# A change to a kernel

A Trainium2 kernel in raw Bass. Each change is traced through the code before it is run; then its result is given, and at the end why.

## The inputs

From the reference program:

~~~python
kernel_name = 'mk_adj_resnorm_d4_adj_r2_22e05a'
~~~

The reference program's inputs, by name, type and shape:

~~~text
x: float32 [4096, 128]
adj: float32 [4096, 4096]
L0_gnn_W_self: float32 [128, 128]
L0_gnn_W_neigh: float32 [128, 128]
L1_gnn_kernel: float32 [128, 128]
L1_gnn_bias: float32 [128]
L2_gnn_W1: float32 [128, 128]
L2_gnn_b1: float32 [128]
L2_gnn_W2: float32 [128, 128]
L2_gnn_b2: float32 [128]
L3_gnn_W: float32 [128, 128]
L3_gnn_b: float32 [128]
~~~

## The kernel

This version passes the check below. Lines that stand in the diff are not repeated here, as marked.

~~~python
import concourse.bass as bass
from concourse import mybir
from contextlib import ExitStack
def kernel_body(
    nc: bass.Bass,
    adj_tiles: bass.AP,
    x_blocks: bass.AP,
    x_t: bass.AP,
    W_self: bass.AP,
    W_neigh: bass.AP,
    L1_kernel: bass.AP,
    L1_bias: bass.AP,
    W1: bass.AP,
    b1: bass.AP,
    W2: bass.AP,
    b2: bass.AP,
    L3_W: bass.AP,
    L3_b: bass.AP,
    out: bass.AP,
):
    fp32 = mybir.dt.float32
    fp32r = mybir.dt.float32r
    ALU = mybir.AluOpType
    ACT = mybir.ActivationFunctionType
    P = 128
    D = x_t.shape[0]
    N = x_t.shape[1]
    CHUNKS, TILES = adj_tiles.shape[0], adj_tiles.shape[1]
    CW = N // CHUNKS
    BPC = CW // P
    BPT = 2
# ... lines 32 to 93 stand in the diff
            return ctx.enter_context(nc.sbuf_tensor(name, shape, dt))
        def pb(name, shape):
            return ctx.enter_context(nc.psum_tensor(name, shape, fp32))
        def sem(name):
            return ctx.enter_context(nc.semaphore(name))
# ... lines 99 to 109 stand in the diff
        w_l1 = sb("w_l1", [P, D])
        w_1 = sb("w_1", [P, D])
        w_2 = sb("w_2", [P, D])
        w_3 = sb("w_3", [P, D])
        b_l1 = sb("b_l1", [P, D])
        b_1 = sb("b_1", [P, D])
        b_2 = sb("b_2", [P, D])
        b_3 = sb("b_3", [P, D])
        ident = sb("ident", [P, P])
        ones = sb("ones", [P, 1])
        minus_half = sb("minus_half", [P, BPC])
        xt = sb("xt", [P, CW])
        t_agg = sb("t_agg", [P, 2, CW])
        t_y = sb("t_y", [P, 2, CW])
# ... lines 124 to 138 stand in the diff
                   (b_2[:], b2.rearrange("d o -> (d o)").partition_broadcast(P)),
                   (b_3[:], L3_b.partition_broadcast(P))]
        W_OF = [w_neigh, w_l1, w_1, w_2, w_3, w_3]
        B_OF = [None, b_l1, b_1, b_2, b_3, b_3]
        x_loaded = [sem(f"x_loaded{k}") for k in range(CHUNKS)]
        raw_loaded = [sem(f"raw_loaded{s}") for s in range(RAW)]
        w_loaded = sem("w_loaded")
        xt_loaded = sem("xt_loaded")
        stored = sem("stored")
        ident_zeroed = sem("ident_zeroed")
        ident_ready = sem("ident_ready")
        ones_ready = sem("ones_ready")
        half_ready = sem("half_ready")
        w_res_ready = sem("w_res_ready")
        hi_ready = sem("hi_ready")
        lo_ready = sem("lo_ready")
        f_done = sem("f_done")
        e_done = sem("e_done")
        deg_step = sem("deg_step")
# ... lines 158 to 166 stand in the diff
        res_ready = sem("res_ready")
        zb_ready = sem("zb_ready")
        silu_ready = sem("silu_ready")
        y_ready = sem("y_ready")
        stats_ready = sem("stats_ready")
        moments_ready = sem("moments_ready")
# ... lines 173 to 179 stand in the diff
        block = ctx.enter_context(nc.Block())
        def cols(t, c):
            return t[:, c * CW:(c + 1) * CW]
        def op_cols(t, p, c):
            return t[:, p % 2, c * CW:(c + 1) * CW]
        def op_block(t, p, j):
# ... lines 186 to 197 stand in the diff
            g = SPLIT_STEP[s]
            if g in EARLY_NO:
                eng.wait_ge(e_done, EARLY_NO[g] + 1)
            else:
# ... lines 202 to 242 stand in the diff
                for b in range(BPT):
                    j = k * BPC + h * BPT + b
                    a_hi = adj_hi[:, s % SPLIT, b * CW:(b + 1) * CW]
                    nc.tensor.matmul(bank, op_block(op_hi, p, j), a_hi, start=first and b == 0, stop=False)
                    nc.tensor.matmul(bank, op_block(op_lo, p, j), a_hi, start=False, stop=False)
# ... lines 248 to 426 stand in the diff
                        wait_split_used(act, s - SPLIT)
                    nc.scalar.copy(adj_hi[:, s % SPLIT, :], raw[:, g % RAW, :]).then_inc(hi_ready, 1)
            act.wait_ge(stored, 16 * CHUNKS)
        @block.vector
        def _(dve):
            def split_x(k):
# ... lines 433 to 527 stand in the diff
                        nc.vector.tensor_tensor(lo, cols(x_rows, c), hi, ALU.subtract).then_inc(op_ready, 1)
                    if p == 2:
                        nc.vector.scalar_tensor_tensor(out=lo, in0=y, scalar=0.0, in1=hi, op0=ALU.max,
                                                       op1=ALU.subtract).then_inc(op_ready, 1)
# ... lines 532 to 558 stand in the diff
            pool.wait_ge(ident_zeroed, 1)
            nc.gpsimd.affine_select(out=ident[:], in_=ident[:], compare_op=ALU.not_equal, fill=1.0, base=0,
                                    pattern=[[-1, P]], channel_multiplier=1).then_inc(ident_ready, 1)
            nc.gpsimd.memset(ones[:], 1.0).then_inc(ones_ready, 1)
# ... lines 563 to 570 stand in the diff
    import concourse.bacc as _bacc
    from concourse import mybir as _mybir
    from concourse.bass_utils import run_bass_kernel_spmd as _run
    P, CW, BPT = 128, 512, 2
    x, adj = _np.asarray(x), _np.asarray(adj)
    n, d = x.shape
    tiles = adj.T.reshape(n // (BPT * P), BPT, P, n // CW, CW).transpose(3, 0, 2, 1, 4)
    arrays = {
        "adj_tiles": tiles.reshape(n // CW, n // (BPT * P), P, BPT * CW),
        "x_blocks": x.reshape(n // P, P, d).transpose(1, 0, 2).reshape(P, n * d // P),
        "x_t": x.T,
        "W_self": L0_gnn_W_self, "W_neigh": L0_gnn_W_neigh, "L1_kernel": L1_gnn_kernel,
        "L1_bias": _np.asarray(L1_gnn_bias).reshape(d, 1), "W1": L2_gnn_W1,
        "b1": _np.asarray(L2_gnn_b1).reshape(d, 1), "W2": L2_gnn_W2, "b2": _np.asarray(L2_gnn_b2).reshape(d, 1),
        "L3_W": L3_gnn_W, "L3_b": _np.asarray(L3_gnn_b),
    }
    arrays = {name: _np.ascontiguousarray(a) for name, a in arrays.items()}
    nc = _bacc.Bacc("TRN2", target_bir_lowering=False, num_devices=1)
    args = [nc.dram_tensor(name, a.shape, _mybir.dt.from_np(a.dtype), kind="ExternalInput").ap()
            for name, a in arrays.items()]
    args.append(nc.dram_tensor("out", (n, d), _mybir.dt.float32, kind="ExternalOutput").ap())
    kernel_body(nc, *args)
    r = _run(nc, [arrays], core_ids=[0])
    return r.results[0]["out"]
~~~

## The check

Each version is built for the chip and then run in the instruction-level simulator with its race detector on. The run must end, and the outputs must be finite and agree with the reference within bounds. A version can fail by a data race, a semaphore race, a deadlock, NaN or inf, wrong values, a read of memory that it has not written, or a refusal by the build. The simulator fills memory that was never written with NaN and refuses most reads of bytes that still belong to an earlier tile. The race detector takes semaphore waits and drains, with what follows from them, as order. Queue order serves between TensorE's matmuls and transposes, except in the row-tile case below; on another engine it does not order a compute instruction's write after an earlier compute instruction's read, whatever the distance. It also counts as data races, when nothing orders them, two engines on one PSUM bank and 32-partition quadrant, reads included; two matmuls from different row tiles of one tiling mode into one bank and quadrant; and two Pool instructions in which different Q7 cores both read or both write the same 16 partitions, the cores being counted from each operand's start partition. A wait on an engine's compute instruction covers its earlier compute instructions. Most reads of SBUF or PSUM bytes last written under another tensor's name are refused, padding included.

## Change 1, to the kernel above

~~~diff
--- before.py
+++ after.py
@@ -32,62 +32,83 @@
     TW = BPT * CW
     PASSES = 6
     LAST = PASSES - 1
-    RAW = 7
-    SPLIT = 7
-    F_BANKS = 4
+    RAW = 8
+    SPLIT = 8
+    BANKS = 6
     EPS = 1e-5
     NORM = [0, 1, 3, 5]
     FIRST_ORDER = (
-        [(i, q, False) for i in range(3) for q in range(8)]
-        + [(3, 3, False), (3, 4, False), (3, 0, True), (3, 5, False), (3, 1, True), (3, 6, False), (3, 2, True),
-           (3, 7, False)]
-        + [(4, 4, False), (4, 0, True), (4, 5, False), (4, 1, True), (4, 6, False), (4, 2, True), (4, 7, False),
-           (4, 3, True)]
-        + [(5, 5, False), (5, 0, True), (5, 1, True), (5, 6, False), (5, 2, True), (5, 3, True), (5, 7, False),
-           (5, 4, True)]
-        + [(6, 6, False), (6, 0, True), (6, 1, True), (6, 2, True), (6, 7, False), (6, 3, True), (6, 4, True),
-           (6, 5, True)]
-        + [(7, 7, False)] + [(7, q, True) for q in range(7)]
+        [(0, i, q, False) for q in range(8) for i in (0, 1)]
+        + [(0, 2, q, False) for q in range(8)]
+        + [(0, 3, 3, False), (0, 3, 4, False), (0, 3, 5, False), (0, 3, 0, True), (0, 3, 6, False), (0, 3, 1, True),
+           (0, 3, 7, False), (0, 3, 2, True)]
+        + [(0, 4, 4, False), (0, 4, 0, True), (0, 4, 5, False), (0, 4, 1, True), (0, 4, 6, False), (0, 4, 2, True),
+           (0, 4, 7, False), (0, 4, 3, True)]
+        + [(0, 5, 5, False), (0, 5, 0, True), (0, 5, 1, True), (0, 5, 6, False), (0, 5, 2, True), (0, 5, 3, True),
+           (0, 5, 7, False), (0, 5, 4, True)]
+        + [(0, 6, 6, False), (0, 6, 0, True), (0, 6, 1, True), (0, 6, 2, True), (0, 6, 7, False), (0, 6, 3, True),
+           (0, 6, 4, True), (0, 6, 5, True)]
+        + [(0, 7, 7, False), (0, 7, 0, True), (0, 7, 1, True), (1, 2, 2, False), (0, 7, 2, True), (0, 7, 3, True),
+           (1, 3, 3, False), (0, 7, 4, True), (0, 7, 5, True), (1, 4, 4, False), (0, 7, 6, True)]
     )
     NEXT_ORDER = (
-        [(1, 1, False), (2, 1, False), (2, 2, False), (3, 3, False), (0, 0, False), (1, 0, False), (4, 4, False),
-         (2, 0, False), (5, 5, False), (5, 6, False)]
-        + [(3, q, True) for q in range(3)] + [(5, 7, False)]
-        + [(4, q, True) for q in range(4)] + [(6, 6, False)]
-        + [(5, q, True) for q in range(5)] + [(6, 7, False)]
-        + [(6, q, True) for q in range(6)] + [(7, 7, False)]
-        + [(7, q, True) for q in range(7)]
+        [(0, 1, 1, False), (0, 2, 1, False), (0, 5, 5, False), (0, 5, 6, False), (0, 5, 7, False)]
+        + [(0, 0, 0, False), (0, 6, 6, False), (0, 1, 0, False), (0, 6, 7, False), (0, 2, 0, False), (0, 7, 7, False)]
+        + [(0, i, q, True) for i in range(3, 7) for q in range(i)]
+        + [(0, 7, 0, True), (0, 7, 1, True), (1, 2, 2, False), (0, 7, 2, True), (0, 7, 3, True), (1, 3, 3, False),
+           (0, 7, 4, True), (0, 7, 5, True), (1, 4, 4, False), (0, 7, 6, True)]
     )
-    def order(p):
-        if p == 0:
-            return FIRST_ORDER
-        return [(i, q, e and p < LAST) for i, q, e in NEXT_ORDER]
     def chunk(p, i):
         return i if p % 2 == 0 else CHUNKS - 1 - i
-    STEPS = [(p, i, q, h, e, p == 0 and not e) for p in range(PASSES) for i, q, e in order(p) for h in range(2)]
+    STEPS = [(s + ahead, chunk(s + ahead, i), chunk(s + ahead, q), h, early and s < LAST, s == 0 and not early
+              and ahead == 0)
+             for s in range(PASSES) for ahead, i, q, early in (FIRST_ORDER if s == 0 else NEXT_ORDER)
+             if s + ahead < PASSES for h in range(2)]
     TOTAL = len(STEPS)
-    FINISHED_AT = {}
-    BEGUN_AT = {}
-    EARLY_FROM = {}
-    EARLY_TO = {}
+    BEGUN = {}
+    ENDED = {}
     SPLIT_NO = {}
     EARLY_NO = {}
-    for g, (p, i, q, h, e, whole) in enumerate(STEPS):
-        n = p * CHUNKS + i
-        FINISHED_AT[n] = g
-        BEGUN_AT.setdefault(n, g)
-        if e:
-            EARLY_TO[n] = g
-            EARLY_FROM.setdefault(n, g)
-            EARLY_NO[g] = len(EARLY_NO)
+    DEG_NO = {}
+    BANK = {}
+    BEFORE = {}
+    FINISH = []
+    last_of = {}
+    for g, (p, r, k, h, e, whole) in enumerate(STEPS):
+        last_of[p, r] = g
+    free = [(b, None) for b in range(BANKS)]
+    for g, (p, r, k, h, e, whole) in enumerate(STEPS):
+        if p == 0:
+            DEG_NO[g] = len(DEG_NO)
         if not whole:
             SPLIT_NO[g] = len(SPLIT_NO)
+        if e:
+            EARLY_NO[g] = len(EARLY_NO)
+        for key in [(p, r)] + [(p + 1, r)] * e:
+            if key not in BANK:
+                BANK[key], BEFORE[key] = free.pop(0)
+                BEGUN[key] = (g, key[0] - p)
+            if last_of[key] == g:
+                ENDED[key] = g
+                free.append((BANK[key], key))
+                FINISH.append(key)
+    FINISH_NO = {key: m for m, key in enumerate(FINISH)}
     SPLIT_STEP = list(SPLIT_NO)
-    EARLY_CHUNKS = list(EARLY_TO)
-    CHUNK_STEPS = 2 * CHUNKS
-    def has_part(n):
-        p, i = n // CHUNKS, n % CHUNKS
-        return p > 0 and (p - 1) * CHUNKS + CHUNKS - 1 - i in EARLY_TO
+    DEG_LAST = {r: [g for g in DEG_NO if STEPS[g][1] == r][-1] for r in range(CHUNKS)}
+    RESIDUAL_FROM = max(g for g in DEG_NO) + 1
+    DEG_FIRST = {r: [g for g in DEG_NO if STEPS[g][1] == r][0] for r in range(CHUNKS)}
+    DEG_ROWS_AT = 1
+    Z_AT = 3
+    SUM_AT = 8
+    RDEG_AT = 8
+    BIAS_AT = 9
+    SILU_AT = 10
+    NORM_AT = 11
+    OP_HI_AT = 12
+    OP_AT = 13
+    TAIL = 14
+    X_SPLIT_AT = 34
+    ROWS_STEP = [6, 14] + [ENDED[0, r - 1] + 11 for r in range(2, CHUNKS)]
     ctx = ExitStack()
     with ctx:
         def sb(name, shape, dt=fp32):
@@ -99,11 +120,10 @@
         op_hi = sb("op_hi", [P, 2, N], fp32r)
         op_lo = sb("op_lo", [P, 2, N], fp32r)
         x_rows = sb("x_rows", [P, N])
-        part = sb("part", [P, N])
         raw = sb("raw", [P, RAW, TW])
         adj_hi = sb("adj_hi", [P, SPLIT, TW], fp32r)
         adj_lo = sb("adj_lo", [P, SPLIT, TW], fp32r)
-        deg_part = sb("deg_part", [P, TW])
+        deg_part = sb("deg_part", [P, 2, TW])
         deg_sum = sb("deg_sum", [P, CW])
         w_res = sb("w_res", [P, D])
         w_neigh = sb("w_neigh", [P, D])
@@ -124,15 +144,13 @@
         t_x = sb("t_x", [P, CW])
         t_aux = sb("t_aux", [P, CW])
         rdeg = sb("rdeg", [P, BPC])
-        stats = sb("stats", [P, BPC, 6])
-        moments = sb("moments", [P, BPC, 2])
-        var_eps = sb("var_eps", [P, BPC])
-        rstd = sb("rstd", [P, BPC])
-        shift = sb("shift", [P, BPC])
-        f_acc = pb("f_acc", [P, F_BANKS, CW])
-        e_acc = pb("e_acc", [P, CW])
+        stats = sb("stats", [P, 2, BPC, 6])
+        moments = sb("moments", [P, 2, BPC, 2])
+        var_eps = sb("var_eps", [P, 2, BPC])
+        rstd = sb("rstd", [P, 2, BPC])
+        shift = sb("shift", [P, 2, BPC])
+        acc = pb("acc", [P, BANKS, CW])
         z_rows = pb("z_rows", [P, 2, CW])
-        p_deg = pb("p_deg", [P, CW])
         WEIGHTS = [(w_res[:], W_self), (w_neigh[:], W_neigh), (w_l1[:], L1_kernel), (w_1[:], W1), (w_2[:], W2),
                    (w_3[:], L3_W), (b_l1[:], L1_bias.rearrange("d o -> (d o)").partition_broadcast(P)),
                    (b_1[:], b1.rearrange("d o -> (d o)").partition_broadcast(P)),
@@ -158,9 +176,8 @@
         deg_ready = sem("deg_ready")
         rows_done = sem("rows_done")
         rows_out = sem("rows_out")
-        agg0_out = sem("agg0_out")
         agg_out = sem("agg_out")
-        part_out = sem("part_out")
+        deg_rows_done = sem("deg_rows_done")
         z_done = sem("z_done")
         deg_clip = sem("deg_clip")
         rdeg_ready = sem("rdeg_ready")
@@ -173,7 +190,7 @@
         var_ready = sem("var_ready")
         rstd_ready = sem("rstd_ready")
         shift_ready = sem("shift_ready")
-        norm0_ready = sem("norm0_ready")
+        edge_norm_ready = sem("edge_norm_ready")
         norm_ready = sem("norm_ready")
         op_hi_ready = sem("op_hi_ready")
         op_ready = sem("op_ready")
@@ -186,12 +203,10 @@
             return t[:, p % 2, j * P:(j + 1) * P]
         def rows4(t):
             return t.rearrange("p (b d) -> p b d", b=BPC)
-        def norm_no(n):
-            return NORM.index(n // CHUNKS) * CHUNKS + n % CHUNKS
+        def norm_no(m):
+            return NORM.index(m // CHUNKS) * CHUNKS + m % CHUNKS
         def op_no(p, k):
-            return p * CHUNKS + (k if p == 0 else chunk(p - 1, k))
-        def early_wait(n):
-            return EARLY_NO[EARLY_TO[n]] + 1
+            return k if p == 0 else CHUNKS + FINISH_NO[p - 1, k]
         def wait_raw(eng, g):
             eng.wait_ge(raw_loaded[g % RAW], 16 * (g // RAW + 1))
         def wait_split_used(eng, s):
@@ -202,41 +217,40 @@
                 eng.wait_ge(f_done, g + 1)
         @block.sync
         def _(sp):
-            for g, (p, i, q, h, e, whole) in enumerate(STEPS):
+            def load_x(k):
+                sp.dma_start(cols(x_rows, k), cols(x_blocks, k)).then_inc(x_loaded[k], 16)
+            for g, (p, r, k, h, e, whole) in enumerate(STEPS):
+                if g % 4 == 0 and g // 4 < CHUNKS:
+                    load_x(g // 4)
                 if g >= RAW:
                     before = g - RAW
                     if STEPS[before][5]:
                         sp.wait_ge(f_done, before + 1)
                     else:
                         sp.wait_ge(lo_ready, SPLIT_NO[before] + 1)
-                    if STEPS[before][0] == 0:
-                        sp.wait_ge(deg_step, before + 1)
-                sp.dma_start(raw[:, g % RAW, :], adj_tiles[chunk(p, i), 2 * chunk(p, q) + h]).then_inc(
-                    raw_loaded[g % RAW], 16)
+                    if before in DEG_NO:
+                        sp.wait_ge(deg_step, DEG_NO[before] + 1)
+                sp.dma_start(raw[:, g % RAW, :], adj_tiles[r, 2 * k + h]).then_inc(raw_loaded[g % RAW], 16)
         @block.tensor
         def _(pe):
-            def finish(g, p, i, q, h, whole):
-                n = p * CHUNKS + i
-                bank = f_acc[:, i % F_BANKS, :]
-                first = BEGUN_AT[n] == g
-                last_step = FINISHED_AT[n] == g
-                if first and n >= F_BANKS:
-                    before = n - F_BANKS
-                    if before < CHUNKS:
-                        pe.wait_ge(agg0_out, before + 1)
-                    else:
-                        pe.wait_ge(agg_out, before - CHUNKS + 1)
-                k = chunk(p, q)
-                if whole:
-                    pe.wait_ge(x_loaded[k], 16)
-                    wait_raw(pe, g)
-                    for b in range(BPT):
-                        j = k * BPC + h * BPT + b
-                        last = nc.tensor.matmul(bank, x_rows[:, j * P:(j + 1) * P],
-                                                raw[:, g % RAW, b * CW:(b + 1) * CW],
-                                                start=first and b == 0, stop=last_step and b == BPT - 1)
-                    last.then_inc(f_done, 1)
-                    return
+            def begin(key, g):
+                first = BEGUN[key][0] == g
+                if first and BEFORE[key] is not None:
+                    pe.wait_ge(agg_out, FINISH_NO[BEFORE[key]] + 1)
+                return first
+            def whole_step(g, p, r, k, h):
+                first, ends = begin((p, r), g), ENDED[p, r] == g
+                bank = acc[:, BANK[p, r], :]
+                pe.wait_ge(x_loaded[k], 16)
+                wait_raw(pe, g)
+                for b in range(BPT):
+                    j = k * BPC + h * BPT + b
+                    last = nc.tensor.matmul(bank, x_rows[:, j * P:(j + 1) * P], raw[:, g % RAW, b * CW:(b + 1) * CW],
+                                            start=first and b == 0, stop=ends and b == BPT - 1)
+                last.then_inc(f_done, 1)
+            def split_step(g, p, r, k, h, done):
+                first, ends = begin((p, r), g), ENDED[p, r] == g
+                bank = acc[:, BANK[p, r], :]
                 s = SPLIT_NO[g]
                 pe.wait_ge(op_ready, op_no(p, k) + 1)
                 pe.wait_ge(hi_ready, s + 1)
@@ -248,179 +262,141 @@
                 pe.wait_ge(lo_ready, s + 1)
                 for b in range(BPT):
                     j = k * BPC + h * BPT + b
-                    last = nc.tensor.matmul(bank, op_block(op_hi, p, j),
-                                            adj_lo[:, s % SPLIT, b * CW:(b + 1) * CW],
-                                            start=False, stop=last_step and b == BPT - 1)
-                last.then_inc(f_done, 1)
-            def early(g, p, i, q, h):
-                n = p * CHUNKS + i
-                s = SPLIT_NO[g]
-                first = EARLY_FROM[n] == g
-                if first and EARLY_CHUNKS.index(n) > 0:
-                    pe.wait_ge(part_out, EARLY_CHUNKS.index(n))
-                k = chunk(p, q)
-                pe.wait_ge(op_ready, op_no(p + 1, k) + 1)
-                for b in range(BPT):
-                    j = k * BPC + h * BPT + b
-                    a_hi = adj_hi[:, s % SPLIT, b * CW:(b + 1) * CW]
-                    a_lo = adj_lo[:, s % SPLIT, b * CW:(b + 1) * CW]
-                    nc.tensor.matmul(e_acc[:], op_block(op_hi, p + 1, j), a_hi, start=first and b == 0, stop=False)
-                    nc.tensor.matmul(e_acc[:], op_block(op_lo, p + 1, j), a_hi, start=False, stop=False)
-                    last = nc.tensor.matmul(e_acc[:], op_block(op_hi, p + 1, j), a_lo, start=False,
-                                            stop=EARLY_TO[n] == g and b == BPT - 1)
-                last.then_inc(e_done, 1)
-            def rows_of_x(c):
+                    last = nc.tensor.matmul(bank, op_block(op_hi, p, j), adj_lo[:, s % SPLIT, b * CW:(b + 1) * CW],
+                                            start=False, stop=ends and b == BPT - 1)
+                last.then_inc(done, 1)
+            def rows_of_x(m):
                 pe.wait_ge(w_res_ready, 1)
-                pe.wait_ge(xt_loaded, 16 * (c + 1))
-                if c > 0:
-                    pe.wait_ge(rows_out, c)
+                pe.wait_ge(xt_loaded, 16 * (m + 1))
+                if m > 0:
+                    pe.wait_ge(rows_out, m)
                 for b in range(BPC):
                     last = nc.tensor.matmul(z_rows[:, 1, b * D:(b + 1) * D], xt[:, b * P:(b + 1) * P], w_res[:],
                                             start=True, stop=True)
                 last.then_inc(rows_done, 1)
-            def times_weight(n):
-                p = n // CHUNKS
+            def degrees(m):
+                pe.wait_ge(deg_ready, m + 1)
+                if m > 0:
+                    pe.wait_ge(y_ready, BPC * m)
+                for b in range(BPC):
+                    last = nc.tensor.matmul(z_rows[:, 0, b:b + 1], deg_sum[:, b * P:(b + 1) * P], ones[:], start=True,
+                                            stop=True)
+                last.then_inc(deg_rows_done, 1)
+            def times_weight(m):
+                p = FINISH[m][0]
+                pe.wait_ge(agg_out, m + 1)
+                bank = z_rows[:, 0 if p == 0 else m % 2, :]
                 if p == 0:
-                    pe.wait_ge(deg_ready, n + 1)
-                    pe.wait_ge(agg0_out, n + 1)
-                    if n > 0:
-                        pe.wait_ge(y_ready, BPC * n)
-                    for b in range(BPC):
-                        nc.tensor.matmul(p_deg[:, b:b + 1], deg_sum[:, b * P:(b + 1) * P], ones[:], start=True,
-                                         stop=True)
-                    bank = z_rows[:, 0, :]
+                    pe.wait_ge(deg_clip, m + 1)
+                elif m == CHUNKS:
+                    pe.wait_ge(y_ready, BPC * CHUNKS)
+                elif m == CHUNKS + 1:
+                    pe.wait_ge(rows_out, CHUNKS)
                 else:
-                    pe.wait_ge(agg_out, n - CHUNKS + 1)
-                    if n == CHUNKS:
-                        pe.wait_ge(y_ready, BPC * CHUNKS)
-                    elif n == CHUNKS + 1:
-                        pe.wait_ge(rows_out, CHUNKS)
-                    else:
-                        pe.wait_ge(zb_ready, n - CHUNKS - 1)
-                    bank = z_rows[:, n % 2, :]
+                    pe.wait_ge(zb_ready, m - CHUNKS - 1)
                 for b in range(BPC):
-                    last = nc.tensor.matmul(bank[:, b * D:(b + 1) * D], t_agg[:, n % 2, b * P:(b + 1) * P],
+                    last = nc.tensor.matmul(bank[:, b * D:(b + 1) * D], t_agg[:, m % 2, b * P:(b + 1) * P],
                                             W_OF[p][:], start=True, stop=True)
                 last.then_inc(z_done, 1)
-            due = None
-            g = 0
-            for p in range(PASSES):
-                for v, (i, q, e) in enumerate(order(p)):
-                    for h in range(2):
-                        finish(g + h, p, i, q, h, STEPS[g + h][5])
-                    if due is not None:
-                        times_weight(due)
-                        due = None
-                    if p == 0 and v == 2:
+            for g in range(0, TOTAL + 2 * Z_AT, 2):
+                for m, key in enumerate(FINISH):
+                    if g < TOTAL + 2 and key[0] == 0 and g - ENDED[key] == DEG_ROWS_AT:
+                        degrees(m)
+                    if g - ENDED[key] == Z_AT:
+                        times_weight(m)
+                if g in ROWS_STEP:
+                    if g == ROWS_STEP[0]:
                         pe.wait_ge(ones_ready, 1)
                         pe.wait_ge(w_loaded, 16 * len(WEIGHTS))
-                    if p == 0 and v % CHUNKS == 3:
-                        rows_of_x(v // CHUNKS)
-                    if FINISHED_AT[p * CHUNKS + i] == g + 1:
-                        due = p * CHUNKS + i
-                    if e:
-                        for h in range(2):
-                            early(g + h, p, i, q, h)
-                        if due is not None:
-                            times_weight(due)
-                            due = None
-                    g += 2
-            times_weight(due)
-        AGG0_AT = 6
-        PART_AT = 6
-        OP_HI_AT = 10
-        AGG_AT = 5
-        BIAS_AT = 7
-        NORM_AT = 8
-        OP_AT = 9
-        TAIL = 12
+                    rows_of_x(ROWS_STEP.index(g))
+                if g >= TOTAL:
+                    continue
+                for v in (g, g + 1):
+                    p, r, k, h, e, whole = STEPS[v]
+                    if whole:
+                        whole_step(v, p, r, k, h)
+                    else:
+                        split_step(v, p, r, k, h, f_done)
+                if e:
+                    for v in (g, g + 1):
+                        split_step(v, p + 1, r, k, STEPS[v][3], e_done)
         @block.scalar
         def _(act):
             def split_x(k):
                 act.wait_ge(x_loaded[k], 16)
                 nc.scalar.copy(op_cols(op_hi, 0, k), cols(x_rows, k)).then_inc(op_hi_ready, 1)
-            def after(n, at):
-                p, c = n // CHUNKS, chunk(n // CHUNKS, n % CHUNKS)
-                if p == 4 and at == BIAS_AT + 1:
-                    act.wait_ge(zb_ready, n - CHUNKS + 1)
-                    if n > 4 * CHUNKS:
-                        act.wait_ge(op_ready, n + CHUNKS)
-                    nc.scalar.activation(t_x[:], t_y[:, n % 2, :], ACT.Silu).then_inc(silu_ready, 1)
-                if p == LAST and at == BIAS_AT + 1:
-                    act.wait_ge(zb_ready, n - CHUNKS + 1)
-                    if n > LAST * CHUNKS:
-                        act.wait_ge(y_ready, BPC * CHUNKS + n - 3 * CHUNKS)
-                    nc.scalar.activation(t_aux[:], t_y[:, n % 2, :], ACT.Silu).then_inc(silu_ready, 1)
-                if p == 0 and at == OP_HI_AT:
-                    act.wait_ge(shift_ready, n + 1)
-                    if n > 0:
-                        act.wait_ge(op_ready, CHUNKS + n)
+            def sum_out(m):
+                key = FINISH[m]
+                act.wait_ge(f_done, ENDED[key] + 1)
+                if m > 1:
+                    act.wait_ge(z_done, m - 1)
+                nc.scalar.copy(t_agg[:, m % 2, :], acc[:, BANK[key], :]).then_inc(agg_out, 1)
+            def self_rows(m):
+                act.wait_ge(rows_done, m + 1)
+                if m > 0:
+                    act.wait_ge(y_ready, BPC * m)
+                nc.scalar.copy(t_aux[:], z_rows[:, 1, :]).then_inc(rows_out, 1)
+                if m + 1 < CHUNKS:
+                    xt_load(m + 1)
+            def after(m, at):
+                p, c = FINISH[m]
+                if at == SUM_AT:
+                    sum_out(m)
+                if p == 0 and at == SUM_AT:
+                    self_rows(m)
+                if p == 4 and at == SILU_AT:
+                    act.wait_ge(zb_ready, m - CHUNKS + 1)
+                    if m > 4 * CHUNKS:
+                        act.wait_ge(op_ready, m + CHUNKS)
+                    nc.scalar.activation(t_x[:], t_y[:, m % 2, :], ACT.Silu).then_inc(silu_ready, 1)
+                if p == LAST and at == SILU_AT:
+                    act.wait_ge(zb_ready, m - CHUNKS + 1)
+                    if m > LAST * CHUNKS:
+                        act.wait_ge(y_ready, BPC * CHUNKS + m - 3 * CHUNKS)
+                    nc.scalar.activation(t_aux[:], t_y[:, m % 2, :], ACT.Silu).then_inc(silu_ready, 1)
+                if p in (0, LAST) and at == OP_HI_AT:
+                    act.wait_ge(shift_ready, norm_no(m) % (2 * CHUNKS) + 1)
+                    if p == 0 and m > 0:
+                        act.wait_ge(op_ready, CHUNKS + m)
+                    if m > LAST * CHUNKS:
+                        act.wait_ge(stored, 16 * (m - LAST * CHUNKS))
                     for b in range(BPC):
                         blk = slice(b * D, (b + 1) * D)
-                        nc.scalar.activation(t_x[:, blk], t_y[:, n % 2, blk], ACT.Identity, bias=shift[:, b:b + 1],
-                                             scale=rstd[:, b:b + 1]).then_inc(norm0_ready, 1)
+                        nc.scalar.activation(t_x[:, blk], t_y[:, m % 2, blk], ACT.Identity, bias=shift[:, m % 2, b:b + 1],
+                                             scale=rstd[:, m % 2, b:b + 1]).then_inc(edge_norm_ready, 1)
                 if p < LAST and at == OP_HI_AT:
                     dst = op_cols(op_hi, p + 1, c)
                     if p == 0:
-                        act.wait_ge(norm0_ready, BPC * (n + 1))
+                        act.wait_ge(edge_norm_ready, BPC * (m + 1))
                         nc.scalar.copy(dst, t_x[:]).then_inc(op_hi_ready, 1)
                     if p in (1, 3):
-                        act.wait_ge(norm_ready, BPC * (norm_no(n) - CHUNKS + 1))
+                        act.wait_ge(norm_ready, BPC * (m % CHUNKS + 1 + (CHUNKS if p == 3 else 0)))
                         nc.scalar.copy(dst, cols(x_rows, c)).then_inc(op_hi_ready, 1)
                     if p == 2:
-                        act.wait_ge(zb_ready, n - CHUNKS + 1)
-                        nc.scalar.activation(dst, t_y[:, n % 2, :], ACT.Relu).then_inc(op_hi_ready, 1)
+                        act.wait_ge(zb_ready, m - CHUNKS + 1)
+                        nc.scalar.activation(dst, t_y[:, m % 2, :], ACT.Relu).then_inc(op_hi_ready, 1)
                     if p == 4:
-                        act.wait_ge(silu_ready, n - 4 * CHUNKS + 1)
+                        act.wait_ge(silu_ready, m - 4 * CHUNKS + 1)
                         nc.scalar.copy(dst, t_x[:]).then_inc(op_hi_ready, 1)
                 if p == LAST and at == OP_HI_AT:
-                    act.wait_ge(norm_ready, BPC * (norm_no(n) - CHUNKS + 1))
+                    act.wait_ge(edge_norm_ready, BPC * (m - 4 * CHUNKS + 1))
                     act.dma_start(out[c * CW:(c + 1) * CW, :].rearrange("(b p) d -> p b d", p=P),
                                   rows4(t_x[:])).then_inc(stored, 16)
-            def sum_out(n):
-                act.wait_ge(f_done, FINISHED_AT[n] + 1)
-                if n > 1:
-                    act.wait_ge(z_done, n - 1)
-                nc.scalar.copy(t_agg[:, n % 2, :], f_acc[:, n % F_BANKS, :]).then_inc(agg0_out, 1)
-            def part_sum(n):
-                p, c = n // CHUNKS, chunk(n // CHUNKS, n % CHUNKS)
-                act.wait_ge(e_done, early_wait(n))
-                if has_part(n):
-                    act.wait_ge(agg_out, n - CHUNKS + 1)
-                nc.scalar.copy(cols(part, c), e_acc[:]).then_inc(part_out, 1)
-            def xt_load(c):
-                if c > 0:
-                    act.wait_ge(rows_done, c)
-                act.dma_start(xt[:], cols(x_t, c)).then_inc(xt_loaded, 16)
-            act.dma_start(cols(x_rows, 0), cols(x_blocks, 0)).then_inc(x_loaded[0], 16)
-            act.dma_start(cols(x_rows, 1), cols(x_blocks, 1)).then_inc(x_loaded[1], 16)
+            def xt_load(m):
+                if m > 0:
+                    act.wait_ge(rows_done, m)
+                act.dma_start(xt[:], cols(x_t, FINISH[m][1])).then_inc(xt_loaded, 16)
+            for dst, src in WEIGHTS[:2]:
+                act.dma_start(dst, src).then_inc(w_loaded, 16)
             xt_load(0)
-            for dst, src in WEIGHTS:
+            for dst, src in WEIGHTS[2:]:
                 act.dma_start(dst, src).then_inc(w_loaded, 16)
-            for k in range(2, CHUNKS):
-                act.dma_start(cols(x_rows, k), cols(x_blocks, k)).then_inc(x_loaded[k], 16)
             for g in range(TOTAL + TAIL):
-                for n in range(CHUNKS):
-                    if g - FINISHED_AT[n] == AGG0_AT:
-                        sum_out(n)
-                for n in range(PASSES * CHUNKS):
-                    after(n, g - FINISHED_AT[n])
-                for n in EARLY_CHUNKS:
-                    if g - EARLY_TO[n] == PART_AT:
-                        part_sum(n)
-                if g >= TOTAL:
-                    continue
-                p, i, q, h, e, whole = STEPS[g]
-                if p == 0 and i == 1 and h == 0:
-                    split_x(g // 2 - CHUNKS)
-                if p == 0 and g % CHUNK_STEPS == 10:
-                    act.wait_ge(rows_done, i + 1)
-                    if i > 0:
-                        act.wait_ge(y_ready, BPC * i)
-                    nc.scalar.copy(t_aux[:], z_rows[:, 1, :]).then_inc(rows_out, 1)
-                    if i + 1 < CHUNKS:
-                        xt_load(i + 1)
-                if not whole:
+                for m, key in enumerate(FINISH):
+                    after(m, g - ENDED[key])
+                if g % 2 == 0 and 0 <= g - X_SPLIT_AT < 2 * CHUNKS:
+                    split_x((g - X_SPLIT_AT) // 2)
+                if g in SPLIT_NO:
                     s = SPLIT_NO[g]
                     wait_raw(act, g)
                     if s >= SPLIT:
@@ -433,95 +409,84 @@
                 dve.wait_ge(op_hi_ready, k + 1)
                 nc.vector.tensor_tensor(op_cols(op_lo, 0, k), cols(x_rows, k), op_cols(op_hi, 0, k).bitcast(fp32),
                                         ALU.subtract).then_inc(op_ready, 1)
-            def degree(g, i):
+            def degree(g, r):
                 wait_raw(dve, g)
                 src = raw[:, g % RAW, :]
-                if g % CHUNK_STEPS == 0:
-                    if i > 0:
-                        dve.wait_ge(deg_ready, i)
-                    nc.vector.tensor_copy(deg_part[:], src).then_inc(deg_step, 1)
+                sums = deg_part[:, r % 2, :]
+                if g == DEG_FIRST[r]:
+                    if r > 1:
+                        dve.wait_ge(deg_ready, r - 1)
+                    nc.vector.tensor_copy(sums, src).then_inc(deg_step, 1)
                 else:
-                    dve.wait_ge(deg_step, g)
-                    nc.vector.tensor_tensor(deg_part[:], deg_part[:], src, ALU.add).then_inc(deg_step, 1)
-                if g % CHUNK_STEPS == CHUNK_STEPS - 1:
-                    dve.wait_ge(deg_step, g + 1)
-                    if i > 0:
-                        dve.wait_ge(z_done, i)
-                    nc.vector.tensor_tensor(deg_sum[:], deg_part[:, 0:CW], deg_part[:, CW:TW],
-                                            ALU.add).then_inc(deg_ready, 1)
-            def moments_of(n):
-                m = norm_no(n)
+                    dve.wait_ge(deg_step, DEG_NO[g])
+                    nc.vector.tensor_tensor(sums, sums, src, ALU.add).then_inc(deg_step, 1)
+                if g == DEG_LAST[r]:
+                    dve.wait_ge(deg_step, DEG_NO[g] + 1)
+                    if r > 0:
+                        dve.wait_ge(deg_rows_done, r)
+                    nc.vector.tensor_tensor(deg_sum[:], sums[:, 0:CW], sums[:, CW:TW], ALU.add).then_inc(deg_ready, 1)
+            def moments_of(m):
+                v = norm_no(m)
                 for b in range(BPC):
-                    nc.vector.bn_stats(stats[:, b, :], t_y[:, n % 2, b * D:(b + 1) * D]).then_inc(stats_ready, 1)
-                dve.wait_ge(stats_ready, BPC * (m + 1))
+                    nc.vector.bn_stats(stats[:, m % 2, b, :], t_y[:, m % 2, b * D:(b + 1) * D]).then_inc(stats_ready, 1)
+                dve.wait_ge(stats_ready, BPC * (v + 1))
                 for b in range(BPC):
-                    nc.vector.bn_aggr(moments[:, b, :], stats[:, b, :]).then_inc(moments_ready, 1)
-                dve.wait_ge(moments_ready, BPC * (m + 1))
-                nc.vector.tensor_scalar(var_eps[:], moments[:, :, 1], EPS, None, ALU.add).then_inc(var_ready, 1)
-            def sum_out(n):
-                p, c = n // CHUNKS, chunk(n // CHUNKS, n % CHUNKS)
-                acc = f_acc[:, n % F_BANKS, :]
-                dve.wait_ge(f_done, FINISHED_AT[n] + 1)
-                dve.wait_ge(z_done, n - 1)
-                if has_part(n):
-                    dve.wait_ge(part_out, EARLY_CHUNKS.index((p - 1) * CHUNKS + CHUNKS - 1 - n % CHUNKS) + 1)
-                    nc.vector.tensor_tensor(t_agg[:, n % 2, :], acc, cols(part, c), ALU.add).then_inc(agg_out, 1)
-                else:
-                    nc.vector.tensor_copy(t_agg[:, n % 2, :], acc).then_inc(agg_out, 1)
-            def after(n, at):
-                p, c = n // CHUNKS, chunk(n // CHUNKS, n % CHUNKS)
-                y = t_y[:, n % 2, :]
+                    nc.vector.bn_aggr(moments[:, m % 2, b, :], stats[:, m % 2, b, :]).then_inc(moments_ready, 1)
+                dve.wait_ge(moments_ready, BPC * (v + 1))
+                nc.vector.tensor_scalar(var_eps[:, m % 2, :], moments[:, m % 2, :, 1], EPS, None, ALU.add).then_inc(var_ready, 1)
+            def after(m, at):
+                p, c = FINISH[m]
+                y = t_y[:, m % 2, :]
+                if p == 0 and at == RDEG_AT:
+                    dve.wait_ge(deg_rows_done, m + 1)
+                    nc.vector.tensor_scalar(rdeg[:], z_rows[:, 0, 0:BPC], 1.0, None, ALU.max).then_inc(deg_clip, 1)
+                    dve.wait_ge(deg_clip, m + 1)
+                    nc.vector.reciprocal(rdeg[:], rdeg[:]).then_inc(rdeg_ready, 1)
                 if p == 0 and at == BIAS_AT:
-                    dve.wait_ge(z_done, n + 1)
-                    nc.vector.tensor_scalar(rdeg[:], p_deg[:, 0:BPC], 1.0, None, ALU.max).then_inc(deg_clip, 1)
-                    dve.wait_ge(deg_clip, n + 1)
-                    nc.vector.reciprocal(rdeg[:], rdeg[:]).then_inc(rdeg_ready, 1)
-                    dve.wait_ge(rdeg_ready, n + 1)
-                    dve.wait_ge(rows_out, n + 1)
+                    dve.wait_ge(rdeg_ready, m + 1)
+                    if m > 1:
+                        dve.wait_ge(edge_norm_ready, BPC * (m - 1))
+                    dve.wait_ge(z_done, m + 1)
+                    dve.wait_ge(rows_out, m + 1)
                     for b in range(BPC):
                         blk = slice(b * D, (b + 1) * D)
                         nc.vector.scalar_tensor_tensor(out=y[:, blk], in0=z_rows[:, 0, blk], scalar=rdeg[:, b:b + 1],
                                                        in1=t_aux[:, blk], op0=ALU.mult,
                                                        op1=ALU.add).then_inc(y_ready, 1)
-                    dve.wait_ge(y_ready, BPC * (n + 1))
-                    moments_of(n)
+                    dve.wait_ge(y_ready, BPC * (m + 1))
+                    moments_of(m)
                 if p > 0 and at == BIAS_AT:
-                    if p == 1:
-                        nc.vector.tensor_tensor(cols(x_rows, c), op_cols(op_hi, 1, c).bitcast(fp32),
-                                                op_cols(op_lo, 1, c).bitcast(fp32), ALU.add).then_inc(res_ready, 1)
-                    dve.wait_ge(z_done, n + 1)
-                    nc.vector.tensor_tensor(rows4(y), rows4(z_rows[:, n % 2, :]),
+                    dve.wait_ge(z_done, m + 1)
+                    if m > LAST * CHUNKS + 1:
+                        dve.wait_ge(edge_norm_ready, BPC * (m - 4 * CHUNKS - 1))
+                    nc.vector.tensor_tensor(rows4(y), rows4(z_rows[:, m % 2, :]),
                                             B_OF[p][:].unsqueeze(1).broadcast_to([P, BPC, D]),
                                             ALU.add).then_inc(zb_ready, 1)
                 if p in (1, 3) and at == BIAS_AT:
-                    dve.wait_ge(zb_ready, n - CHUNKS + 1)
+                    dve.wait_ge(zb_ready, m - CHUNKS + 1)
                     if p == 1:
-                        dve.wait_ge(res_ready, n - CHUNKS + 1)
+                        dve.wait_ge(res_ready, m - CHUNKS + 1)
                     nc.vector.scalar_tensor_tensor(out=y, in0=y, scalar=0.0, in1=cols(x_rows, c), op0=ALU.max,
                                                    op1=ALU.add).then_inc(y_ready, 1)
-                    dve.wait_ge(y_ready, BPC * CHUNKS + norm_no(n) - CHUNKS + 1)
-                    moments_of(n)
-                if p == LAST and at == BIAS_AT + 1:
-                    dve.wait_ge(silu_ready, n - 4 * CHUNKS + 1)
+                    dve.wait_ge(y_ready, BPC * CHUNKS + norm_no(m) - CHUNKS + 1)
+                    moments_of(m)
+                if p == LAST and at == SILU_AT:
+                    dve.wait_ge(silu_ready, m - 4 * CHUNKS + 1)
                     nc.vector.tensor_tensor(y, t_aux[:], cols(x_rows, c), ALU.add).then_inc(y_ready, 1)
-                    dve.wait_ge(y_ready, BPC * CHUNKS + norm_no(n) - CHUNKS + 1)
-                    moments_of(n)
-                if p == 0 and at == NORM_AT:
-                    dve.wait_ge(rstd_ready, norm_no(n) + 1)
-                    nc.vector.scalar_tensor_tensor(out=shift[:], in0=moments[:, :, 0], scalar=-1.0, in1=rstd[:],
+                    dve.wait_ge(y_ready, BPC * CHUNKS + norm_no(m) - CHUNKS + 1)
+                    moments_of(m)
+                if p in (0, LAST) and at == NORM_AT:
+                    dve.wait_ge(rstd_ready, norm_no(m) + 1)
+                    nc.vector.scalar_tensor_tensor(out=shift[:, m % 2, :], in0=moments[:, m % 2, :, 0], scalar=-1.0, in1=rstd[:, m % 2, :],
                                                    op0=ALU.mult, op1=ALU.mult).then_inc(shift_ready, 1)
-                norm_at = NORM_AT + 1 if p == LAST else NORM_AT
-                if p in (1, 3, LAST) and at == norm_at:
-                    dve.wait_ge(rstd_ready, norm_no(n) + 1)
-                    if p == LAST and n > LAST * CHUNKS:
-                        dve.wait_ge(stored, 16 * (n - LAST * CHUNKS))
+                if p in (1, 3) and at == NORM_AT:
+                    dve.wait_ge(rstd_ready, norm_no(m) + 1)
                     for b in range(BPC):
-                        blk = slice(b * D, (b + 1) * D)
-                        dst = t_x[:, blk] if p == LAST else x_rows[:, c * CW + b * D:c * CW + (b + 1) * D]
-                        nc.vector.tensor_scalar(dst, y[:, blk], moments[:, b, 0:1], rstd[:, b:b + 1], ALU.subtract,
-                                                ALU.mult).then_inc(norm_ready, 1)
+                        nc.vector.tensor_scalar(x_rows[:, c * CW + b * D:c * CW + (b + 1) * D],
+                                                y[:, b * D:(b + 1) * D], moments[:, m % 2, b, 0:1], rstd[:, m % 2, b:b + 1],
+                                                ALU.subtract, ALU.mult).then_inc(norm_ready, 1)
                 if p < LAST and at == OP_AT:
-                    dve.wait_ge(op_hi_ready, n + CHUNKS + 1)
+                    dve.wait_ge(op_hi_ready, m + CHUNKS + 1)
                     hi = op_cols(op_hi, p + 1, c).bitcast(fp32)
                     lo = op_cols(op_lo, p + 1, c)
                     if p in (1, 3):
@@ -532,27 +497,21 @@
                     if p in (0, 4):
                         nc.vector.tensor_tensor(lo, t_x[:], hi, ALU.subtract).then_inc(op_ready, 1)
             for g in range(TOTAL + TAIL):
-                for n in range(CHUNKS, PASSES * CHUNKS):
-                    if g - FINISHED_AT[n] == AGG_AT:
-                        sum_out(n)
-                for n in range(PASSES * CHUNKS):
-                    after(n, g - FINISHED_AT[n])
-                if g >= TOTAL:
-                    continue
-                p, i, q, h, e, whole = STEPS[g]
+                for m, key in enumerate(FINISH):
+                    after(m, g - ENDED[key])
                 if g == 4:
                     dve.wait_ge(ident_ready, 1)
                     dve.wait_ge(w_loaded, 16 * len(WEIGHTS))
                     nc.vector.tensor_tensor(w_res[:], w_res[:], ident[:], ALU.add).then_inc(w_res_ready, 1)
-                if p == 0 and i == 1 and h == 0:
-                    split_x(g // 2 - CHUNKS)
-                if not whole:
+                if g % 2 == 0 and 0 <= g - X_SPLIT_AT < 2 * CHUNKS:
+                    split_x((g - X_SPLIT_AT) // 2)
+                if g in SPLIT_NO:
                     s = SPLIT_NO[g]
                     dve.wait_ge(hi_ready, s + 1)
                     nc.vector.tensor_tensor(adj_lo[:, s % SPLIT, :], raw[:, g % RAW, :],
                                             adj_hi[:, s % SPLIT, :].bitcast(fp32), ALU.subtract).then_inc(lo_ready, 1)
-                if p == 0:
-                    degree(g, i)
+                if g in DEG_NO:
+                    degree(g, STEPS[g][1])
         @block.gpsimd
         def _(pool):
             nc.gpsimd.memset(ident[:], 0.0).then_inc(ident_zeroed, 1)
@@ -563,8 +522,15 @@
             nc.gpsimd.memset(minus_half[:], -0.5).then_inc(half_ready, 1)
             pool.wait_ge(half_ready, 1)
             for m in range(len(NORM) * CHUNKS):
+                if CHUNKS <= m < 2 * CHUNKS:
+                    c = FINISH[m][1]
+                    if m == CHUNKS:
+                        pool.wait_ge(f_done, RESIDUAL_FROM)
+                        pool.wait_ge(op_ready, 2 * CHUNKS)
+                    nc.gpsimd.tensor_tensor(cols(x_rows, c), op_cols(op_hi, 1, c).bitcast(fp32),
+                                            op_cols(op_lo, 1, c).bitcast(fp32), ALU.add).then_inc(res_ready, 1)
                 pool.wait_ge(var_ready, m + 1)
-                nc.gpsimd.tensor_tensor(rstd[:], var_eps[:], minus_half[:], ALU.pow).then_inc(rstd_ready, 1)
+                nc.gpsimd.tensor_tensor(rstd[:, m % 2, :], var_eps[:, m % 2, :], minus_half[:], ALU.pow).then_inc(rstd_ready, 1)
 def kernel(x, adj, L0_gnn_W_self, L0_gnn_W_neigh, L1_gnn_kernel, L1_gnn_bias, L2_gnn_W1, L2_gnn_b1, L2_gnn_W2,
            L2_gnn_b2, L3_gnn_W, L3_gnn_b):
     import numpy as _np
~~~

### Trace

**Step 1, the hunks.**
- Constants: `RAW` and `SPLIT` go 7 to 8, `BANKS = 6`. New `FIRST_ORDER`/`NEXT_ORDER` carry an `ahead` field, new `BANK`, `BEFORE`, `FINISH`, `FINISH_NO`, `DEG_NO`. New offsets include `SUM_AT = 8`, `OP_HI_AT = 12`, `OP_AT = 13`, `X_SPLIT_AT = 34`, `ROWS_STEP`.
- Buffers: `part` goes, `deg_part` and the statistics are doubled, PSUM becomes `acc` (6) plus `z_rows` (2).
- Semaphores: `agg0_out`, `part_out`, `norm0_ready` go; `deg_rows_done`, `edge_norm_ready` come.
- Numbering: `norm_no`, `op_no` by finish order.
- Sync queue: x loads interleaved with adjacency loads.
- TensorE: `begin`, `whole_step`, `split_step`, `rows_of_x`, `degrees`, `times_weight`, new loop.
- ScalarE: `sum_out` for all passes, `self_rows`, edge normalization, `xt_load(m)`, x split by `X_SPLIT_AT`.
- VectorE: `degree`, `moments_of`, `after`, new loop.
- Pool: residual add, `rstd` by parity.

**Step 2, space.** D = 128, N = 4096, CW = 512, TW = 1024, CHUNKS = 8. Per partition: `raw`, `adj_hi`, `adj_lo` take 3 x 32768 = 98304 bytes; `op_hi`, `op_lo` 65536; `x_rows` 16384; `deg_part` 8192; `deg_sum` 2048; ten weights and biases 5120; `ident` 512; `xt` 2048; `t_agg`, `t_y` 8192; `t_x`, `t_aux` 4096. That is 210432. The small tensors add 4 + 16 + 16 + 192 + 64 + 32 x 3 = 388, giving 210820 before small padding. The Trainium skill's SBUF page leaves about 208 KiB (212992) usable, so it fits. PSUM is 6 + 2 = 8 banks, exactly full.

**Step 3, step numbers.** Each order entry gives two steps. Rows 0 and 1 alternate over eight q: row 0's last pair is 28, 29, row 1's is 30, 31. So `ENDED[0,0] = 29`, `ENDED[0,1] = 31`. Row 2 occupies 32 to 47, row 3 48 to 63, and later rows end at 79, 95, 111; row 7 with three ahead pairs ends at 133. Does `free.pop(0)` ever find an empty list? In row 7, partial rows (1,3) to (1,7) hold five banks and row 7 the sixth. Six are used and none more: the ahead entries belong to rows already begun. In pass 1, row 2 takes row 7's freed bank, and rows 1 and 0 begin after (1,7) and (1,6) end. The list suffices.

**Step 4, coverage.** Is a product lost? Pass 1 row 3 gets k = 0, 1, 2 early, k = 3 from `(1, 4, 4, False)`, and k = 7, 6, 5, 4 from i = 4. Row 4 gets 0 to 3 early, 4 ahead, 5 to 7 later. Row 7 gets 0 to 6 early and 7 from `(0, 0, 0, False)`. Sums are complete.

**Step 5, TensorE's first trips.** At g = 0, 2, 4 the whole steps run on `x_loaded` and `raw_loaded`. The sync queue issues x chunk k at g = 4k. TensorE's x chunk k is first needed at g = 4k too, in the same trip, so that closes. Raw slot reuse at g = 8 needs `f_done` 1 and `deg_step` 1; VectorE's `degree(0, 0)` gives the latter.
At g = 6, `ROWS_STEP[0]`, `rows_of_x(0)` waits `w_res_ready` 1 and `xt_loaded` 16. ScalarE issues `xt_load(0)` before its loop. VectorE adds the identity in its trip g = 4, so both arrive. `rows_done` becomes 1.

**Step 6, TensorE at g = 14.** `ROWS_STEP = [6, 14] + ...`, so `ROWS_STEP.index(14)` is 1 and `rows_of_x(1)` is met before the whole steps 14 and 15. It has `pe.wait_ge(xt_loaded, 16 * (m + 1))`, that is 32, then `pe.wait_ge(rows_out, m)`, that is 1. Who supplies them early enough?
The only load of `xt` after the first is `xt_load(m + 1)` in `self_rows(m)`, and `rows_out` is incremented only in `self_rows` as well. `self_rows(0)` is called in `after` when `p == 0 and at == SUM_AT`, so in ScalarE's trip 29 + 8 = 37. Immediately before it the same trip runs `sum_out(0)`, with `act.wait_ge(f_done, ENDED[key] + 1)`, that is `f_done` 30.
When TensorE stands at g = 14 it has issued steps 0 to 13, so `f_done` can reach only 14. Steps 14 to 29 are behind the blocked wait on that same queue. ScalarE therefore stops at `f_done` 30, `xt_load(1)` is never issued, `xt_loaded` stays 16, and `rows_out` stays 0.
Could ScalarE bypass it? Its queue is in order and `sum_out(m)` precedes `self_rows(m)` in the text. The removed block, `if p == 0 and g % CHUNK_STEPS == 10`, had placed the copy and the `xt_load` at step 10, with no `f_done` wait; nothing in the new code replaces that placement. The cycle is closed: TensorE needs ScalarE's load, ScalarE needs TensorE's step 29.

**Step 7, the others at that time.** The sync queue stalls when slot release needs `f_done` 15, and VectorE then stalls in `wait_raw`. No semaphore has another source.

**Step 8, the op counters, taken independently.** VectorE trip 42 runs m = 0 at `OP_AT` and waits `op_hi_ready` 9. ScalarE by then gives x chunks 0 to 3, m = 0 (trip 41), and x chunk 4 (trip 42): six. In trip 43 m = 1 waits `shift_ready` 2 and `op_ready` 9. VectorE issues that shift after the m = 0 block in trip 42, because m ascends. This is a second cycle, later than the first.

**Step 9, places met before step 14.** Is any race or unwritten read possible earlier? `deg_part[:, r % 2, :]` is first copied at `DEG_FIRST` (g = 0 for row 0, g = 2 for row 1), and each later add waits `DEG_NO[g]` increments. `x_rows` is guarded by its own semaphore per chunk. `rows_of_x(0)` writes `z_rows` bank 1, with no reader yet. `w_res` is written after the wait for all `w_loaded` increments and `ident_ready`. The three engines' operands are legal: Pool touches only SBUF, and the PSUM output is fp32. Nothing fails there.

**Step 10, weighing.** The blocking at g = 14 depends on no timing: it holds on every schedule, before the second cycle of step 8 and before any output exists. The forecast is that the run stops with TensorE waiting on `xt_loaded` and ScalarE on `f_done`.

Verdict before the run: it deadlocks (chance of passing: 2 in 100).

### Result

The version deadlocked.

~~~text
DeadlockException: Deadlock detected!
simulate(): machine quiescent with 15 timeline(s) still parked — deadlock:
  Core 0: PE waits for ACT, ACT waits for PE.
  Core 0: PE is stuck at I-1284 (EventSemaphore, just before kernel.py:274): xt_loaded (Sem117) is 16 and must be >= 32. ACT I-8196 (DMACopy, kernel.py:388) would add 16, but comes 2 instructions after I-8192, where ACT is stuck; 6 
~~~

## Trying a fix

Step 6 found this: PE stands at `xt_loaded` 16 of 32, and the ACT DMACopy I-8196 follows I-8192, where ACT is stuck. The message is cut. `ROWS_STEP` must place row product 1 after `self_rows(0)`; step 8's cycle needs an earlier `X_SPLIT_AT`.

~~~diff
--- before.py
+++ after.py
@@ -108,6 +108,6 @@
     OP_AT = 13
     TAIL = 14
-    X_SPLIT_AT = 34
-    ROWS_STEP = [6, 14] + [ENDED[0, r - 1] + 11 for r in range(2, CHUNKS)]
+    X_SPLIT_AT = 26
+    ROWS_STEP = [6] + [ENDED[0, r - 1] + 11 for r in range(1, CHUNKS)]
     ctx = ExitStack()
     with ctx:
~~~

Row product 1 moves to g = 40. Its load and `rows_out` come from ScalarE trip 37, which needs only `f_done` 30; trip 39 then waits for `rows_done` 2, and TensorE reaches it through whole steps. The x splits occupy trips 26 to 40, before `OP_HI_AT` at 41 and `OP_AT` at 42, so the counts run in order. No buffer grows. The remaining risk is a race in the later passes, which this run never reached. Chance of passing: 85 in 100.

The patched version passed the check.

The run confirms that the patched version completes and passes; it was not run on a chip. The patch cures both cycles and keeps `self_rows` at `SUM_AT`, giving up the early place of `rows_of_x(1)` at g = 14 and the late x splits. Neither value was tested alone. One phrase of the forecast is false, "which needs only `f_done` 30": `self_rows(0)` also waits for `rows_done` 1, which TensorE gives at g = 6. The way to g = 40 is also more than whole steps: `times_weight(1)` at g = 34 waits for `agg_out` 2, which `sum_out(1)` gives in ScalarE's trip 39 ahead of the wait for `rows_done` 2.

## Why change 1 failed

The rule comes from the code: two in-order queues stop when each waits for an increment that stands behind the other's wait. Before change 1, ScalarE's copy at step 10 of each row had no `f_done` wait ahead of it that TensorE could not meet.

The second cycle (not run by itself) follows the same rule. Before the change, ScalarE issued all eight x splits, by step 30, before it waited for the shift of row 1. The change starts the splits at 34, so three splits stand behind that wait.

A chip would hang too (not run); the debugging page of the Trainium skill names unsatisfiable semaphore waits as a cause of hangs.

The trace in hindsight. The forecast of a deadlock was right, and step 6 decided it. That ScalarE's own wait is `f_done` 30 is read from the code; the printed part of the message says only that ACT waits for PE. The byte total 210820, the row ends 29, 31 and 133, and the limit of six banks all recount. The second cycle of step 8 holds in the code: four x splits, one m = 0 copy and a fifth split make six of nine. The failing run stops before reaching it. The patched version does not have it, since `X_SPLIT_AT = 26` puts all eight splits in trips 26 to 40, before trip 41. Steps 6 and 8 did not rest on left-out lines.

To carry over. When a buffer's evacuation and reload are moved to another point of an engine's unrolled schedule, check that every wait now standing ahead of that reload on the same queue can be met by what the consumer's queue issues before it needs the reload. Do this separately for each index whose consumer has a hand-set place, here indices 0 and 1.
